# A change to a kernel

A Trainium2 kernel in raw Bass. Each change is traced through the code before it is run; then its result is given, and at the end why.

## The kernel

This version passes the check below.

~~~python
import concourse.bass as bass
from concourse import mybir
from contextlib import ExitStack
def dlrm_tower(nc, dense_rows, ids, picked_ids, gathered_tables, picked_tables,
               w1_chunks, b1_cols, w2, b2_cols, w3_cols, out):
    fp32 = mybir.dt.float32
    fp32r = mybir.dt.float32r
    i32 = mybir.dt.int32
    ALU = mybir.AluOpType
    ACT = mybir.ActivationFunctionType
    P = 128
    FG = len(gathered_tables) - LATE
    FP, B = picked_ids.shape
    F = FG + FP
    D = gathered_tables[0].shape[1]
    T = B // P
    S = 2
    G = P // S
    H = 4 // S
    R = P // H
    Q = S * H
    GH = G // H
    QUADS = []
    TILE_QUADS = []
    for t in range(T):
        features = FG + (LATE if t == 0 else 0)
        QUADS += [(t, list(range(f, min(f + 4, features)))) for f in range(0, features, 4)]
        TILE_QUADS.append(len(QUADS))
    NQ = len(QUADS)
    def looked_up(k):
        return slice(P if k >= FP - LATE else 0, B)
    def how_many(k):
        return B - looked_up(k).start
    GB = 16 // S
    GU = 2 * GB
    U = GH // GU
    DN = dense_rows.shape[0]
    NC = len(CHUNKS)
    PAIR_ROWS = [sum(end - first for step, offset, first, end in chunk) for chunk in CHUNKS]
    DENSE_IN = 2
    DH = DN // DENSE_IN
    ROWS = [n + (DH if c < DENSE_IN else 0) for c, n in enumerate(PAIR_ROWS)]
    N1 = w2.shape[0] // P
    N2 = w2.shape[1] // P
    ORDER = [0, 2, 1, 3]
    V = P
    CH = [t.shape[0] // V for t in picked_tables]
    CM = max(CH)
    WARM_UP = 14
    BY_ACT = [2 if chunks == min(CH) and k > 0 else 3 for k, chunks in enumerate(CH)]
    HOT_SPLIT = 3
    TABLES = 3
    RING = 10
    DUE = [1, 2, 3, 4, 5, 6, 7, 8, 9]
    PROGRESS_AT = [0, 0, 0, 0, 1, 2, 3, 4, 5, 7, 8, 9, 10, 12, 13, 14, 15, 16, 17, 18, 20,
                   21, 22, 23, 24, 25, 26, 27, 28, 29, 30, 31, 32, 33, 34, 35, 36, 37, 38, 39, 40,
                   42, 43, 44, 45, 47, 48, 49, 51, 52, 53, 54, 56, 56, 58, 58, 60, 61, 62, 63, 64, 66]
    DURING_PICKS = len(DUE)
    BY_CHUNK = (0, T - 1)
    L1_SIGNALS = [0, N1, N1 + 2, N1 + 4]
    SP_READS = [(0, 1), (0, 1, 2), (0, 1, 2), (0,)]
    ACT_READS = [(2,), (), (), (1,)]
    POOL_READS = (2,)
    ctx = ExitStack()
    with ctx:
        def sb(name, shape, dt=fp32):
            return ctx.enter_context(nc.sbuf_tensor(name, shape, dt))
        def pb(name, shape, dt=fp32):
            return ctx.enter_context(nc.psum_tensor(name, shape, dt))
        def sem(name):
            return ctx.enter_context(nc.semaphore(name))
        ids_sb = sb("ids_sb", [P, T * FG + LATE], i32)
        pick_ids = sb("pick_ids", [V, TABLES, B], i32)
        row_int = sb("row_int", [V, 2, CM], i32)
        row_no = sb("row_no", [V, 2, CM])
        table = sb("table", [V, TABLES, CM, D])
        parts = sb("parts", [V, 2, 2, CM, D], fp32r)
        hot = sb("hot", [V, 2, CM, B], fp32r)
        ident = sb("ident", [P, P])
        rows = sb("rows", [P, RING, 4, D])
        ET = sb("ET", [P, T, G, F, S])
        gram = sb("gram", [P, 2, S, F, GH])
        zT = sb("zT", [P, T, NC, P])
        w1_sb = sb("w1_sb", [P, NC, N1 * P])
        w2_sb = sb("w2_sb", [P, N1, N2 * P])
        w3_sb = sb("w3_sb", [P, N2])
        b1_sb = sb("b1_sb", [P, N1])
        b2_sb = sb("b2_sb", [P, N2])
        h1 = sb("h1", [P, N1, P])
        h2 = sb("h2", [P, N2, P])
        y_sb = table[0:1, 0, 0:B // D, :].rearrange("o a d -> o (a d)")
        psT = pb("psT", [P, 2, 4, P])
        psG = pb("psG", [P, 2, 2, 512])
        psH = pb("psH", [P, 2, 4, P])
        def h1_psum(t, n):
            return psG[:, n // 2, n % 2, 0:P] if t in BY_CHUNK else psH[:, n // 2, n % 2, :]
        def h2_psum(t, n):
            return psH[:, n, 2, :] if t == T - 1 else psH[:, 0, 2 + n, :]
        def y_psum(t):
            return psH[0:1, 0 if t == T - 1 else 1, 3, :]
        def picked_psum(k):
            if k == FP - 2:
                return psH[:, 0, 0:T - 1, :].rearrange("p t s -> p (t s)")
            return psG[:, 0, 0, 0:B - P] if k == FP - 1 else psG[:, k % 2, 0, :]
        psN = psH[:, 1, 0, 0:2 * CM].rearrange("p (x c) -> p x c", x=2)
        grams = nc.dram_tensor("pair_grams", (T, S, G, F * GH), fp32, kind="Internal").ap()
        ids_in = sem("ids_in")
        banks_zero = sem("banks_zero")
        ident_zero = sem("ident_zero")
        ident_ready = sem("ident_ready")
        w1_in = sem("w1_in")
        w2_in = sem("w2_in")
        small_in = sem("small_in")
        dense_in = sem("dense_in")
        gathered = [sem(f"gathered_{n}") for n in range(NQ)]
        pick_ids_in = [sem(f"pick_ids_in_{k}") for k in range(FP)]
        row_int_ready = sem("row_int_ready")
        row_no_ready = sem("row_no_ready")
        table_in = [sem(f"table_in_{k}") for k in range(FP)]
        distance_ready = sem("distance_ready")
        last_hot_ready = sem("last_hot_ready")
        hot_ready = sem("hot_ready")
        high_ready = sem("high_ready")
        first_half_ready = sem("first_half_ready")
        low_ready = sem("low_ready")
        filled = sem("filled")
        picked = sem("picked")
        progress = sem("progress")
        picked_out = sem("picked_out")
        et_dve = sem("et_dve")
        et_act = sem("et_act")
        multiplied = [sem(f"multiplied_{h}") for h in range(H)]
        gram_dve = sem("gram_dve")
        gram_act = sem("gram_act")
        gram_out = [sem(f"gram_out_{t}") for t in range(T)]
        chunk_in = [[sem(f"chunk_in_{t}_{c}") for c in range(NC)] for t in range(T)]
        l1_done = sem("l1_done")
        l2_done = sem("l2_done")
        l3_done = sem("l3_done")
        h1_dve = sem("h1_dve")
        h1_act = sem("h1_act")
        h2_dve = sem("h2_dve")
        h2_act = sem("h2_act")
        y_ready = sem("y_ready")
        out_done = sem("out_done")
        def write_gram(eng, t, s):
            eng.dma_start(grams[t, s, :, :], gram[s:P:S, t % 2, s, :, :].rearrange("q j g -> q (j g)")
                          ).then_inc(gram_out[t], 16)
        def wait_written(eng, t):
            eng.wait_ge(gram_out[t], 16 * S)
        def read_pairs(eng, t, c):
            r = 0
            for step, offset, first, end in CHUNKS[c]:
                n = end - first
                src = grams[t, :, :, :].rearrange("s (h i) x -> (s h) (i x)", h=H)
                src = src[:, 0:step * GH * end].rearrange("q (m k g) -> k m q g", k=step, g=GH)
                eng.dma_start(zT[r:r + n, t, c, :].rearrange("r (q g) -> r q g", q=Q),
                              src[offset, first:end, :, :]).then_inc(chunk_in[t][c], 16)
                r += n
        def row_number(k, c):
            return row_no[:, int(CH[k] != min(CH)), c:c + 1]
        BY_DVE = [n >= DURING_PICKS and n % 2 == 0 for n in range(NQ)]
        def wait_copied(eng, n):
            if sum(BY_DVE[:n]):
                eng.wait_ge(et_dve, sum(BY_DVE[:n]))
            if n - sum(BY_DVE[:n]):
                eng.wait_ge(et_act, n - sum(BY_DVE[:n]))
        def quad_views(n):
            t, fs = QUADS[n]
            return (ET[:, t, :, fs[0]:fs[-1] + 1, :],
                    psT[:, n % 2, 0:len(fs), :].rearrange("d f (s g) -> d g f s", s=S))
        def unit_views(m, bank):
            t, u = divmod(m, U)
            g = GU * u + GB * bank
            return (gram[:, t % 2, :, :, g:g + GB].rearrange("p s j g -> p g j s"),
                    psG[:, m % 2, bank, 0:GB * S * F].rearrange("p (g j s) -> p g j s", j=F, s=S))
        def units(t):
            return [("unit", U * t + u) for u in range(U)]
        def quads(a, b):
            return [("quad", n) for n in range(a, b)]
        def mlp(t):
            return [("layer1", t), ("layer2", t), ("layer2_end", t)]
        steps = units(0) + [("write", 0), ("prepare", FP - 1), ("pick", FP - 2)] + quads(9, 10) + [("pick", FP - 1)]
        steps += quads(10, 12) + [("read", 0)] + units(1) + [("write", 1), ("layer1", 0)] + quads(12, 13)
        steps += [("layer2", 0), ("layer2_end", 0), ("unit", 2 * U), ("layer3", 0), ("unit", 2 * U + 1), ("write", 2)]
        steps += quads(13, 14) + [("layer1", 1)] + quads(14, 16) + [("layer2", 1), ("layer2_end", 1)]
        steps += quads(16, 17) + [("layer3", 1)] + units(3) + [("write", 3)]
        steps += mlp(2) + [("read", T - 1), ("layer3", T - 2), ("chunk", 0), ("chunk", 1), ("chunk", 2),
                           ("relu1", T - 1), ("layer2", T - 1), ("layer3", T - 1)]
        block = ctx.enter_context(nc.Block())
        @block.sync
        def _(sp):
            sp.dma_start(ids_sb[:, :], ids).then_inc(ids_in, 16)
            for k in range(FP):
                if k >= TABLES:
                    sp.wait_ge(hot_ready, 2 * (k - TABLES + 1))
                    sp.wait_ge(last_hot_ready, k - TABLES + 1)
                if k > 0:
                    sp.dma_start(pick_ids[:, k % TABLES, :], picked_ids[k].partition_broadcast(V)
                                 ).then_inc(pick_ids_in[k], 16)
                if k >= TABLES:
                    sp.wait_ge(low_ready, 2 * (k - TABLES + 1))
                sp.dma_start(table[:, k % TABLES, 0:CH[k], :],
                             picked_tables[k].rearrange("(p c) d -> p c d", c=CH[k])).then_inc(table_in[k], 16)
                if k == TABLES - 1:
                    for c in range(DENSE_IN):
                        sp.dma_start(zT[PAIR_ROWS[c]:ROWS[c], :, c, :],
                                     dense_rows[DH * c:DH * (c + 1), :].rearrange("k (t p) -> k t p", p=P)).then_inc(dense_in, 16)
                    sp.dma_start(b1_sb[:, :], b1_cols).then_inc(small_in, 16)
                    sp.dma_start(b2_sb[:, :], b2_cols).then_inc(small_in, 16)
                    sp.dma_start(w3_sb[:, :], w3_cols).then_inc(small_in, 16)
            sp.wait_ge(hot_ready, 2 * (FP - 1))
            sp.dma_start(w1_sb[:, :, :], w1_chunks).then_inc(w1_in, 16)
            for t in range(T):
                sp.wait_ge(gram_dve, U * (t + 1))
                sp.wait_ge(gram_act, U * (t + 1))
                write_gram(sp, t, 0)
                wait_written(sp, t)
                for c in SP_READS[t]:
                    read_pairs(sp, t, c)
                if t == 0:
                    sp.dma_start(w2_sb[:, :, :], w2.rearrange("(k p) n -> p k n", p=P)).then_inc(w2_in, 16)
            sp.wait_ge(y_ready, T)
            sp.dma_start(out.rearrange("b o -> o b"), y_sb[:, :]).then_inc(out_done, 16)
            sp.wait_ge(out_done, 16)
        @block.gpsimd
        def _(pool):
            pool.memset(ident[:, :], 0.0).then_inc(ident_zero, 1)
            pool.wait_ge(ident_zero, 1)
            pool.affine_select(out=ident[:, :], in_=ident[:, :], compare_op=ALU.not_equal, fill=1.0, base=0,
                               pattern=[[-1, P]], channel_multiplier=1).then_inc(ident_ready, 1)
            for x, chunks in enumerate((min(CH), max(CH))):
                pool.iota(row_int[:, x, :], pattern=[[1, CM]], base=0, channel_multiplier=chunks
                          ).then_inc(row_int_ready, 1)
            pool.wait_ge(row_int_ready, 2)
            pool.wait_ge(ids_in, 16)
            number = 0
            for n in range(NQ):
                t, fs = QUADS[n]
                if n >= RING:
                    pool.wait_ge(filled, n - RING + 1)
                for x, f in enumerate(fs):
                    if PROGRESS_AT[number] > 0:
                        pool.wait_ge(progress, PROGRESS_AT[number])
                    pool.indirect_dma_start(
                        out=rows[:, n % RING, x, :], out_offset=None, in_=gathered_tables[f],
                        in_offset=bass.IndirectOffsetOnAxis(ap=ids_sb[:, number:number + 1], axis=0),
                    ).then_inc(gathered[n], 16)
                    number += 1
            wait_written(pool, T - 1)
            for c in POOL_READS:
                read_pairs(pool, T - 1, c)
        @block.tensor
        def _(pe):
            def transposes(n):
                fs = QUADS[n][1]
                pe.wait_ge(gathered[n], 16 * len(fs))
                if n >= 2:
                    wait_copied(pe, n - 1)
                for x, f in enumerate(fs):
                    last = pe.transpose(psT[:, n % 2, x, :], rows[:, n % RING, x, :], ident[:, :])
                last.then_inc(filled, 1)
            def pick(k):
                if k == FP - 1:
                    pe.wait_ge(gram_dve, 1)
                elif k >= 2:
                    pe.wait_ge(picked_out, k - 1)
                for x, ready in enumerate((high_ready, low_ready)):
                    if k == 0 and x == 0:
                        pe.wait_ge(first_half_ready, 1)
                    elif x == 0:
                        pe.wait_ge(ready, k + 1)
                    for c in range(CH[k]):
                        if x == 1 and c in (0, CH[k] // 2):
                            pe.wait_ge(ready, 2 * k + (1 if c == 0 else 2))
                        if k == 0 and x == 0 and c == CH[k] // 2:
                            pe.wait_ge(high_ready, 1)
                        if x == 0:
                            if c in (0, HOT_SPLIT):
                                pe.wait_ge(hot_ready, 2 * k + (1 if c == 0 else 2))
                            elif c == CH[k] - BY_ACT[k]:
                                pe.wait_ge(last_hot_ready, k + 1)
                        last = pe.matmul(picked_psum(k), parts[:, k % 2, x, c, :], hot[:, k % 2, c, looked_up(k)],
                                         start=x == 0 and c == 0, stop=x == 1 and c == CH[k] - 1)
                        if c == CH[k] // 2 - 1 or c == CH[k] - 1 - x:
                            last.then_inc(progress, 1)
                last.then_inc(picked, 1)
            def product_unit(m):
                t, u = divmod(m, U)
                if u == 0:
                    wait_copied(pe, TILE_QUADS[t])
                if m == 0:
                    pe.wait_ge(picked_out, FP - LATE)
                    pe.wait_ge(banks_zero, 1)
                if m == U:
                    pe.wait_ge(picked_out, FP)
                for bank in range(2):
                    if m >= 2:
                        pe.wait_ge(gram_act if bank else gram_dve, m - 1)
                    for x in range(GB):
                        for h in range(H):
                            group = ET[:, t, GH * h + GU * u + GB * bank + x, :, :].rearrange("d f s -> d (f s)")
                            last = pe.matmul(psG[R * h:R * h + S * F, m % 2, bank, S * F * x:S * F * (x + 1)],
                                             group, group, start=True, stop=True)
                            if x == GB - 1:
                                last.then_inc(multiplied[h], 1)
                            if x == GB // 2 - 1 and h == H - 1:
                                last.then_inc(progress, 1)
            def layer1(t):
                for c in range(NC):
                    pe.wait_ge(chunk_in[t][c], 16 * len(CHUNKS[c]))
                if t > 0:
                    pe.wait_ge(y_ready, t)
                for n in range(N1):
                    for c in range(NC):
                        last = pe.matmul(h1_psum(t, n), w1_sb[0:ROWS[c], c, P * n:P * (n + 1)],
                                         zT[0:ROWS[c], t, c, :], start=c == 0, stop=c == NC - 1)
                        if c == 0:
                            last.then_inc(progress, 1)
                    if n % 2 == 1:
                        last.then_inc(l1_done, 1)
            def layer1_chunk(t, c):
                products = U * (T if t == T - 1 else 2)
                if c == 0 and t == 0:
                    pe.wait_ge(w1_in, 16)
                    pe.wait_ge(dense_in, 16 * DENSE_IN)
                pe.wait_ge(chunk_in[t][c], 16 * len(CHUNKS[c]))
                for n in ORDER if c == NC - 1 else range(N1):
                    if c == 0:
                        pe.wait_ge(gram_act if n % 2 else gram_dve, products - 1 + n // 2)
                    last = pe.matmul(h1_psum(t, n), w1_sb[0:ROWS[c], c, P * n:P * (n + 1)],
                                     zT[0:ROWS[c], t, c, :], start=c == 0, stop=c == NC - 1)
                    if c == NC - 1:
                        last.then_inc(l1_done, 1)
                    elif n == N1 - 1:
                        last.then_inc(progress, 1)
            def layer2(t, outputs):
                if t == 0:
                    pe.wait_ge(w2_in, 16)
                if t not in BY_CHUNK:
                    pe.wait_ge(h1_dve, 2 * (t + 1))
                    order = [(k, n) for n in outputs for k in range(N1)]
                else:
                    order = [(k, n) for n in outputs for k in ORDER]
                first, end = order[0][0], order[-1][0]
                for k, n in order:
                    if n == 0:
                        pe.wait_ge(h1_dve if k < 2 else h1_act, 2 * t + 1 + k % 2)
                    last = pe.matmul(h2_psum(t, n), w2_sb[:, k, P * n:P * (n + 1)], h1[:, k, :],
                                     start=k == first, stop=k == end)
                    if k == end:
                        last.then_inc(l2_done, 1)
                    elif k == first:
                        last.then_inc(progress, 1)
            def layer3(t):
                if t == 0:
                    pe.wait_ge(small_in, 48)
                elif t < T - 1:
                    pe.wait_ge(y_ready, t)
                for k in range(N2):
                    if k == 1 and t == T - 1:
                        pe.wait_ge(h2_act, 1)
                    else:
                        pe.wait_ge(h2_dve, N2 * t + k + 1)
                    last = pe.matmul(y_psum(t), w3_sb[:, k:k + 1], h2[:, k, :], start=k == 0, stop=k == N2 - 1)
                last.then_inc(l3_done, 1)
            pe.wait_ge(ident_ready, 1)
            for x in range(WARM_UP):
                pe.matmul(psH[:, 0, 0, :], ident[:, :], ident[:, :], start=True, stop=True)
            for x in range(FP - LATE):
                pick(x)
                for n in range(DURING_PICKS):
                    if DUE[n] == x:
                        transposes(n)
            for step, x in steps:
                if step == "pick":
                    pick(x)
                elif step == "unit":
                    product_unit(x)
                elif step == "quad":
                    transposes(x)
                elif step == "layer1" and x in BY_CHUNK:
                    for c in range(NC):
                        layer1_chunk(x, c)
                elif step == "layer1":
                    layer1(x)
                elif step == "layer2":
                    layer2(x, range(1 if x < T - 1 else N2))
                elif step == "layer2_end":
                    layer2(x, range(1, N2))
                elif step == "layer3":
                    layer3(x)
                elif step == "chunk":
                    layer1_chunk(T - 1, x)
        @block.vector
        def _(dve):
            def quad_copy(n):
                if BY_DVE[n]:
                    dve.wait_ge(filled, n + 1)
                    dve.tensor_copy(*quad_views(n)).then_inc(et_dve, 1)
            def make_hot(k):
                dve.wait_ge(pick_ids_in[k], 16)
                if k >= 2:
                    dve.wait_ge(picked, k - 1)
                own = CH[k] - BY_ACT[k]
                for first, end in ((0, HOT_SPLIT), (HOT_SPLIT, own)):
                    shape = [V, end - first, how_many(k)]
                    numbers = psN[:, int(CH[k] != min(CH)), first:end]
                    dve.tensor_tensor(hot[:, k % 2, first:end, looked_up(k)], pick_ids[:, k % TABLES, looked_up(k)].unsqueeze(1).to_broadcast(shape),
                                      numbers.unsqueeze(2).to_broadcast(shape), ALU.is_equal).then_inc(hot_ready, 1)
            def split_low(k):
                dve.wait_ge(high_ready, k + 1)
                half = CH[k] // 2
                for first, end in ((0, half), (half, CH[k])):
                    dve.tensor_tensor(parts[:, k % 2, 1, first:end, :], table[:, k % TABLES, first:end, :],
                                      parts[:, k % 2, 0, first:end, :], ALU.subtract).then_inc(low_ready, 1)
            def unit_copies(m):
                if m // U >= 2:
                    wait_written(dve, m // U - 2)
                for h in range(H):
                    dve.wait_ge(multiplied[h], 2 * m + 1)
                dve.tensor_copy(*unit_views(m, 0)).then_inc(gram_dve, 1)
            def relu1(t):
                for n in range(2):
                    dve.wait_ge(l1_done, L1_SIGNALS[t] + 1 + (2 * n if t in BY_CHUNK else 0))
                    dve.tensor_scalar(h1[:, n, :], h1_psum(t, n), b1_sb[:, n:n + 1], 0.0, ALU.add, ALU.max
                                      ).then_inc(h1_dve, 1)
            def relu2(t):
                if t < T - 1:
                    dve.wait_ge(l2_done, N2 * (t + 1))
                else:
                    dve.wait_ge(l2_done, N2 * t + 1)
                for n in range(N2 if t < T - 1 else 1):
                    dve.tensor_scalar(h2[:, n, :], h2_psum(t, n), b2_sb[:, n:n + 1], 0.0, ALU.add, ALU.max
                                      ).then_inc(h2_dve, 1)
            def take_y(t):
                dve.wait_ge(l3_done, t + 1)
                dve.tensor_copy(y_sb[:, P * t:P * (t + 1)], y_psum(t)).then_inc(y_ready, 1)
            dve.memset(psG[:, :, 1, :], 0.0).then_inc(banks_zero, 1)
            dve.wait_ge(row_no_ready, 2)
            for k in range(FP - 1):
                make_hot(k)
                split_low(k)
            dve.wait_ge(small_in, 48)
            for step, x in steps:
                if step == "prepare":
                    make_hot(x)
                    split_low(x)
                elif step == "unit":
                    unit_copies(x)
                elif step == "quad":
                    quad_copy(x)
                elif step in ("layer1", "relu1"):
                    relu1(x)
                elif step == "layer2_end" or step == "layer2" and x == T - 1:
                    relu2(x)
                elif step == "layer3":
                    take_y(x)
        @block.scalar
        def _(act):
            def quad_copy(n):
                if not BY_DVE[n]:
                    act.wait_ge(filled, n + 1)
                    act.copy(*quad_views(n)).then_inc(et_act, 1)
            def pick_copy(k):
                act.wait_ge(picked, k + 1)
                tiles = how_many(k) // P
                act.copy(ET[:, T - tiles:T, :, F - 1 - k, :], picked_psum(k).rearrange("d (t s g) -> d t g s", t=tiles, s=S)
                         ).then_inc(picked_out, 1)
            def split_high(k):
                act.wait_ge(table_in[k], 16)
                if k >= 2:
                    act.wait_ge(picked, k - 1)
                half = CH[k] // 2
                if k == 0:
                    act.copy(parts[:, k % 2, 0, 0:half, :], table[:, k % TABLES, 0:half, :]).then_inc(first_half_ready, 1)
                    act.copy(parts[:, k % 2, 0, half:CH[k], :], table[:, k % TABLES, half:CH[k], :]).then_inc(high_ready, 1)
                else:
                    act.copy(parts[:, k % 2, 0, 0:CH[k], :], table[:, k % TABLES, 0:CH[k], :]).then_inc(high_ready, 1)
            def make_last_hot(k, first=0, end=None):
                act.wait_ge(pick_ids_in[k], 16)
                for c in range(CH[k] - BY_ACT[k], CH[k])[first:end]:
                    act.activation(hot[:, k % 2, c, looked_up(k)], pick_ids[:, k % TABLES, looked_up(k)], ACT.Abs, bias=row_number(k, c),
                                   scale=-1.0).then_inc(distance_ready, 1)
            def finish_last_hot(k):
                act.wait_ge(distance_ready, sum(BY_ACT[:k + 1]))
                last = hot[:, k % 2, CH[k] - BY_ACT[k]:CH[k], looked_up(k)]
                act.activation(last, last, ACT.Relu, bias=1.0, scale=-1.0).then_inc(last_hot_ready, 1)
            def unit_copies(m):
                if m // U >= 2:
                    wait_written(act, m // U - 2)
                for h in range(H):
                    act.wait_ge(multiplied[h], 2 * m + 2)
                act.copy(*unit_views(m, 1)).then_inc(gram_act, 1)
            def write_half(t):
                act.wait_ge(gram_dve, U * (t + 1))
                act.wait_ge(gram_act, U * (t + 1))
                write_gram(act, t, 1)
            def read_half(t):
                wait_written(act, t)
                for c in ACT_READS[t]:
                    read_pairs(act, t, c)
            def relu1(t):
                for n in range(2, 4):
                    act.wait_ge(l1_done, L1_SIGNALS[t] + 2 + (2 * (n - 2) if t in BY_CHUNK else 0))
                    act.activation(h1[:, n, :], h1_psum(t, n), ACT.Relu, bias=b1_sb[:, n:n + 1]).then_inc(h1_act, 1)
            def last_relu2():
                act.wait_ge(l2_done, N2 * T)
                act.activation(h2[:, 1, :], h2_psum(T - 1, 1), ACT.Relu, bias=b2_sb[:, 1:2]).then_inc(h2_act, 1)
            act.dma_start(pick_ids[:, 0, :], picked_ids[0].partition_broadcast(V)).then_inc(pick_ids_in[0], 16)
            act.wait_ge(row_int_ready, 2)
            act.copy(row_no[:, :, :], row_int[:, :, :]).then_inc(row_no_ready, 1)
            act.copy(psN, row_int[:, :, :]).then_inc(row_no_ready, 1)
            act.wait_ge(row_no_ready, 2)
            make_last_hot(0, 0, 2)
            split_high(0)
            make_last_hot(0, 2)
            finish_last_hot(0)
            for x in range(FP - LATE):
                split_high(x + 1)
                make_last_hot(x + 1)
                if x + 1 < FP - LATE:
                    finish_last_hot(x + 1)
                pick_copy(x)
                if x + 1 == FP - LATE:
                    finish_last_hot(x + 1)
                for n in range(DURING_PICKS):
                    if DUE[n] == x:
                        quad_copy(n)
            split_high(FP - 1)
            act.wait_ge(small_in, 48)
            for step, x in steps:
                if step == "prepare":
                    make_last_hot(x)
                elif step == "pick":
                    pick_copy(x)
                    if x + 1 < FP:
                        finish_last_hot(x + 1)
                elif step == "unit":
                    unit_copies(x)
                elif step == "quad":
                    quad_copy(x)
                elif step == "write":
                    write_half(x)
                elif step == "read":
                    read_half(x)
                elif step in ("layer1", "relu1"):
                    relu1(x)
                elif step == "layer2" and x == T - 1:
                    last_relu2()
def feature_order(sizes, picked):
    by_size = sorted(range(len(sizes)), key=lambda f: (-sizes[f], f))
    gather, pick = by_size[:-picked], by_size[-picked:]
    return gather, pick[::-1]
def chunk_rows(features, n_dense):
    n = len(features)
    def pair(i, j):
        a, b = sorted((features[i], features[j]))
        return a * n - a * (a + 1) // 2 + b - a - 1
    chunks = [[pair(*divmod(step * m + offset, n)) for step, offset, first, end in chunk for m in range(first, end)]
              for chunk in CHUNKS]
    for c in range(2):
        chunks[c] += [n * (n - 1) // 2 + x for x in range(n_dense // 2 * c, n_dense // 2 * (c + 1))]
    return [c + [-1] * (128 - len(c)) for c in chunks]
PICKED = 12
LATE = 2
CHUNKS = [[(7, 1, 0, 104), (28, 7, 0, 13)], [(7, 2, 0, 104), (28, 7, 13, 26)], [(7, 3, 0, 104), (28, 14, 0, 13)]]
def kernel(**inputs):
    import numpy as np
    import concourse.bacc as bacc
    from concourse.bass_utils import run_bass_kernel_spmd
    def columns(v):
        return np.ascontiguousarray(np.asarray(v).reshape(-1, 128).T)
    ids = np.asarray(inputs["ids"])
    n_dense = inputs["dense_ctx"].shape[1]
    gather, pick = feature_order([inputs[f"tbl_{f}"].shape[0] for f in range(ids.shape[1])], PICKED)
    w1 = np.asarray(inputs["W_top1"])
    w1_chunks = np.zeros((128, len(CHUNKS), w1.shape[1]), w1.dtype)
    for c, chunk in enumerate(chunk_rows(gather + pick[::-1], n_dense)):
        for p, row in enumerate(chunk):
            if row >= 0:
                w1_chunks[p, c] = w1[row]
    gathered = gather + pick[:-1 - LATE:-1]
    arrays = {
        "in_dense": np.ascontiguousarray(np.asarray(inputs["dense_ctx"]).T),
        "in_ids": np.ascontiguousarray(np.concatenate([ids[:128, gathered]] + [ids[b:b + 128, gather] for b in range(128, len(ids), 128)], 1)),
        "in_picked_ids": np.ascontiguousarray(ids[:, pick].T),
        "in_w1": w1_chunks,
        "in_b1": columns(inputs["b_top1"]),
        "in_w2": np.ascontiguousarray(inputs["W_top2"]),
        "in_b2": columns(inputs["b_top2"]),
        "in_w3": columns(inputs["W_top3"]),
    }
    for f in gather + pick:
        table = np.asarray(inputs[f"tbl_{f}"])
        if f in pick:
            table = np.concatenate([table, np.zeros((-len(table) % 128, table.shape[1]), table.dtype)])
        arrays[f"in_tbl_{f}"] = np.ascontiguousarray(table)
    nc = bacc.Bacc("TRN2", target_bir_lowering=False, num_devices=1)
    aps = {name: nc.dram_tensor(name, a.shape, mybir.dt.from_np(a.dtype), kind="ExternalInput").ap()
           for name, a in arrays.items()}
    out = nc.dram_tensor("out_y", (ids.shape[0], 1), mybir.dt.float32, kind="ExternalOutput").ap()
    dlrm_tower(nc, aps["in_dense"], aps["in_ids"], aps["in_picked_ids"],
               [aps[f"in_tbl_{f}"] for f in gathered], [aps[f"in_tbl_{f}"] for f in pick],
               aps["in_w1"], aps["in_b1"], aps["in_w2"], aps["in_b2"], aps["in_w3"], out)
    r = run_bass_kernel_spmd(nc, [arrays], core_ids=[0])
    return r.results[0]["out_y"]
~~~

## The check

Each version is built for the chip and then run in the instruction-level simulator with its race detector on. The run must end, and the outputs must be finite and agree with the reference within bounds. A version can fail by a data race, a semaphore race, a deadlock, NaN or inf, wrong values, a read of memory that it has not written, or a refusal by the build. The simulator fills memory that was never written with NaN and refuses most reads of bytes that still belong to an earlier tile.

## Change 1, to the kernel above

~~~diff
--- before.py
+++ after.py
@@ -2,7 +2,7 @@
 from concourse import mybir
 from contextlib import ExitStack
 def dlrm_tower(nc, dense_rows, ids, picked_ids, gathered_tables, picked_tables,
-               w1_chunks, b1_cols, w2, b2_cols, w3_cols, out):
+               w1_chunks, b1_cols, w2, b2_cols, b2_row, w3_cols, w3_row, out):
     fp32 = mybir.dt.float32
     fp32r = mybir.dt.float32r
     i32 = mybir.dt.int32
@@ -86,18 +86,25 @@
         w3_sb = sb("w3_sb", [P, N2])
         b1_sb = sb("b1_sb", [P, N1])
         b2_sb = sb("b2_sb", [P, N2])
-        h1 = sb("h1", [P, N1, P])
+        h1 = sb("h1", [P, 2, N1, P])
         h2 = sb("h2", [P, N2, P])
-        y_sb = table[0:1, 0, 0:B // D, :].rearrange("o a d -> o (a d)")
+        b2_rows = sb("b2_rows", [P, N2 * P])
+        w3_rows = sb("w3_rows", [P, N2 * P])
+        h2_rows = sb("h2_rows", [P, N2 * P])
+        y_cols = sb("y_cols", [P, T - 1])
+        y_rows = sb("y_rows", [T - 1, P])
+        y_sb = table[0:1, 0, 0, 0:P]
         psT = pb("psT", [P, 2, 4, P])
         psG = pb("psG", [P, 2, 2, 512])
         psH = pb("psH", [P, 2, 4, P])
         def h1_psum(t, n):
             return psG[:, n // 2, n % 2, 0:P] if t in BY_CHUNK else psH[:, n // 2, n % 2, :]
-        def h2_psum(t, n):
-            return psH[:, n, 2, :] if t == T - 1 else psH[:, 0, 2 + n, :]
-        def y_psum(t):
-            return psH[0:1, 0 if t == T - 1 else 1, 3, :]
+        def h2_rows_psum(t):
+            return (psT[:, t % 2, 0:2, :] if t else psH[:, 0, 2:4, :]).rearrange("p n s -> p (n s)")
+        def last_h2_psum(n):
+            return psH[:, n, 2, :]
+        y_psum = psH[0:1, 0, 3, :]
+        y_rows_psum = psT[0:T - 1, 1, 0, :]
         def picked_psum(k):
             if k == FP - 2:
                 return psH[:, 0, 0:T - 1, :].rearrange("p t s -> p (t s)")
@@ -139,6 +146,10 @@
         l3_done = sem("l3_done")
         h1_dve = sem("h1_dve")
         h1_act = sem("h1_act")
+        rows_added = sem("rows_added")
+        y_cols_ready = sem("y_cols_ready")
+        y_turned = sem("y_turned")
+        y_rows_ready = sem("y_rows_ready")
         h2_dve = sem("h2_dve")
         h2_act = sem("h2_act")
         y_ready = sem("y_ready")
@@ -169,24 +180,27 @@
             t, fs = QUADS[n]
             return (ET[:, t, :, fs[0]:fs[-1] + 1, :],
                     psT[:, n % 2, 0:len(fs), :].rearrange("d f (s g) -> d g f s", s=S))
-        def unit_views(m, bank):
+        def copied_by_dve(t):
+            return U * (t + 1) + (1 if t == T - 1 else 0)
+        def unit_pieces(m):
+            if m < U * T - 1:
+                return [(0, GB, psG[:, m % 2, 0, :]), (GB, GU, psG[:, m % 2, 1, :])]
+            return [(0, GB, psG[:, 1, 0, :]), (GB, GB + GB // 2, psG[:, 1, 1, :]),
+                    (GB + GB // 2, GU, psT[:, 1, :, :].rearrange("p f s -> p (f s)"))]
+        def unit_views(m, piece):
             t, u = divmod(m, U)
-            g = GU * u + GB * bank
-            return (gram[:, t % 2, :, :, g:g + GB].rearrange("p s j g -> p g j s"),
-                    psG[:, m % 2, bank, 0:GB * S * F].rearrange("p (g j s) -> p g j s", j=F, s=S))
+            first, end, bank = unit_pieces(m)[piece]
+            return (gram[:, t % 2, :, :, GU * u + first:GU * u + end].rearrange("p s j g -> p g j s"),
+                    bank[:, 0:S * F * (end - first)].rearrange("p (g j s) -> p g j s", j=F, s=S))
         def units(t):
             return [("unit", U * t + u) for u in range(U)]
         def quads(a, b):
             return [("quad", n) for n in range(a, b)]
-        def mlp(t):
-            return [("layer1", t), ("layer2", t), ("layer2_end", t)]
         steps = units(0) + [("write", 0), ("prepare", FP - 1), ("pick", FP - 2)] + quads(9, 10) + [("pick", FP - 1)]
         steps += quads(10, 12) + [("read", 0)] + units(1) + [("write", 1), ("layer1", 0)] + quads(12, 13)
-        steps += [("layer2", 0), ("layer2_end", 0), ("unit", 2 * U), ("layer3", 0), ("unit", 2 * U + 1), ("write", 2)]
-        steps += quads(13, 14) + [("layer1", 1)] + quads(14, 16) + [("layer2", 1), ("layer2_end", 1)]
-        steps += quads(16, 17) + [("layer3", 1)] + units(3) + [("write", 3)]
-        steps += mlp(2) + [("read", T - 1), ("layer3", T - 2), ("chunk", 0), ("chunk", 1), ("chunk", 2),
-                           ("relu1", T - 1), ("layer2", T - 1), ("layer3", T - 1)]
+        steps += [("layer2", 0)] + units(2) + [("write", 2)] + quads(13, 14) + [("layer1", 1)] + quads(14, 17)
+        steps += units(3) + [("write", 3), ("layer1", 2), ("layer2", 1), ("layer2", 2), ("read", T - 1), ("turn", 0)]
+        steps += [("chunk", 0), ("chunk", 1), ("chunk", 2), ("relu1", T - 1), ("last_layer2", 0), ("last_layer3", 0)]
         block = ctx.enter_context(nc.Block())
         @block.sync
         def _(sp):
@@ -209,10 +223,12 @@
                     sp.dma_start(b1_sb[:, :], b1_cols).then_inc(small_in, 16)
                     sp.dma_start(b2_sb[:, :], b2_cols).then_inc(small_in, 16)
                     sp.dma_start(w3_sb[:, :], w3_cols).then_inc(small_in, 16)
+                    sp.dma_start(b2_rows[:, :], b2_row.partition_broadcast(P)).then_inc(small_in, 16)
+                    sp.dma_start(w3_rows[:, :], w3_row.partition_broadcast(P)).then_inc(small_in, 16)
             sp.wait_ge(hot_ready, 2 * (FP - 1))
             sp.dma_start(w1_sb[:, :, :], w1_chunks).then_inc(w1_in, 16)
             for t in range(T):
-                sp.wait_ge(gram_dve, U * (t + 1))
+                sp.wait_ge(gram_dve, copied_by_dve(t))
                 sp.wait_ge(gram_act, U * (t + 1))
                 write_gram(sp, t, 0)
                 wait_written(sp, t)
@@ -220,9 +236,11 @@
                     read_pairs(sp, t, c)
                 if t == 0:
                     sp.dma_start(w2_sb[:, :, :], w2.rearrange("(k p) n -> p k n", p=P)).then_inc(w2_in, 16)
-            sp.wait_ge(y_ready, T)
-            sp.dma_start(out.rearrange("b o -> o b"), y_sb[:, :]).then_inc(out_done, 16)
-            sp.wait_ge(out_done, 16)
+            sp.wait_ge(y_rows_ready, 1)
+            sp.dma_start(out[0:B - P, :].rearrange("(t p) o -> t (p o)", p=P), y_rows[:, :]).then_inc(out_done, 16)
+            sp.wait_ge(y_ready, 1)
+            sp.dma_start(out[B - P:B, :].rearrange("p o -> o p"), y_sb).then_inc(out_done, 16)
+            sp.wait_ge(out_done, 32)
         @block.gpsimd
         def _(pool):
             pool.memset(ident[:, :], 0.0).then_inc(ident_zero, 1)
@@ -294,23 +312,26 @@
                     pe.wait_ge(banks_zero, 1)
                 if m == U:
                     pe.wait_ge(picked_out, FP)
-                for bank in range(2):
-                    if m >= 2:
-                        pe.wait_ge(gram_act if bank else gram_dve, m - 1)
-                    for x in range(GB):
+                for piece, (first, end, bank) in enumerate(unit_pieces(m)):
+                    if m >= 2 and piece < 2:
+                        pe.wait_ge(gram_act if piece else gram_dve, m - 1)
+                    for x in range(end - first):
                         for h in range(H):
-                            group = ET[:, t, GH * h + GU * u + GB * bank + x, :, :].rearrange("d f s -> d (f s)")
-                            last = pe.matmul(psG[R * h:R * h + S * F, m % 2, bank, S * F * x:S * F * (x + 1)],
+                            group = ET[:, t, GH * h + GU * u + first + x, :, :].rearrange("d f s -> d (f s)")
+                            last = pe.matmul(bank[R * h:R * h + S * F, S * F * x:S * F * (x + 1)],
                                              group, group, start=True, stop=True)
-                            if x == GB - 1:
+                            if x == end - first - 1:
                                 last.then_inc(multiplied[h], 1)
-                            if x == GB // 2 - 1 and h == H - 1:
+                            if x == GB // 2 - 1 and h == H - 1 and piece < 2 and end - first == GB:
                                 last.then_inc(progress, 1)
             def layer1(t):
                 for c in range(NC):
                     pe.wait_ge(chunk_in[t][c], 16 * len(CHUNKS[c]))
-                if t > 0:
-                    pe.wait_ge(y_ready, t)
+                if t == 1:
+                    pe.wait_ge(rows_added, 1)
+                if t == 2:
+                    pe.wait_ge(h1_dve, 4)
+                    pe.wait_ge(h1_act, 4)
                 for n in range(N1):
                     for c in range(NC):
                         last = pe.matmul(h1_psum(t, n), w1_sb[0:ROWS[c], c, P * n:P * (n + 1)],
@@ -334,36 +355,36 @@
                         last.then_inc(l1_done, 1)
                     elif n == N1 - 1:
                         last.then_inc(progress, 1)
-            def layer2(t, outputs):
+            def layer2_rows(t):
                 if t == 0:
                     pe.wait_ge(w2_in, 16)
-                if t not in BY_CHUNK:
-                    pe.wait_ge(h1_dve, 2 * (t + 1))
-                    order = [(k, n) for n in outputs for k in range(N1)]
-                else:
-                    order = [(k, n) for n in outputs for k in ORDER]
-                first, end = order[0][0], order[-1][0]
-                for k, n in order:
-                    if n == 0:
-                        pe.wait_ge(h1_dve if k < 2 else h1_act, 2 * t + 1 + k % 2)
-                    last = pe.matmul(h2_psum(t, n), w2_sb[:, k, P * n:P * (n + 1)], h1[:, k, :],
-                                     start=k == first, stop=k == end)
-                    if k == end:
+                if t == 1:
+                    pe.wait_ge(gram_dve, copied_by_dve(T - 1))
+                pe.wait_ge(h1_dve, 2 * (t + 1))
+                for k in range(N1):
+                    if k >= 2:
+                        pe.wait_ge(h1_act, 2 * t + 1 + k % 2)
+                    last = pe.matmul(h2_rows_psum(t), h1[:, t % 2, k, :], w2_sb[:, k, :], start=k == 0, stop=k == N1 - 1)
+                    if k == N1 - 1:
                         last.then_inc(l2_done, 1)
-                    elif k == first:
+                    elif k != 1:
                         last.then_inc(progress, 1)
-            def layer3(t):
-                if t == 0:
-                    pe.wait_ge(small_in, 48)
-                elif t < T - 1:
-                    pe.wait_ge(y_ready, t)
+            def last_layer2():
+                for n in range(N2):
+                    for k in ORDER:
+                        if n == 0:
+                            pe.wait_ge(h1_dve if k < 2 else h1_act, 2 * (T - 1) + 1 + k % 2)
+                        last = pe.matmul(last_h2_psum(n), w2_sb[:, k, P * n:P * (n + 1)], h1[:, (T - 1) % 2, k, :],
+                                         start=k == ORDER[0], stop=k == ORDER[-1])
+                    last.then_inc(l2_done, 1)
+            def last_layer3():
                 for k in range(N2):
-                    if k == 1 and t == T - 1:
-                        pe.wait_ge(h2_act, 1)
-                    else:
-                        pe.wait_ge(h2_dve, N2 * t + k + 1)
-                    last = pe.matmul(y_psum(t), w3_sb[:, k:k + 1], h2[:, k, :], start=k == 0, stop=k == N2 - 1)
+                    pe.wait_ge(h2_act if k else h2_dve, 1)
+                    last = pe.matmul(y_psum, w3_sb[:, k:k + 1], h2[:, k, :], start=k == 0, stop=k == N2 - 1)
                 last.then_inc(l3_done, 1)
+            def turn_y():
+                pe.wait_ge(y_cols_ready, T - 1)
+                pe.transpose(y_rows_psum, y_cols[:, :], ident[:, :]).then_inc(y_turned, 1)
             pe.wait_ge(ident_ready, 1)
             for x in range(WARM_UP):
                 pe.matmul(psH[:, 0, 0, :], ident[:, :], ident[:, :], start=True, stop=True)
@@ -385,11 +406,14 @@
                 elif step == "layer1":
                     layer1(x)
                 elif step == "layer2":
-                    layer2(x, range(1 if x < T - 1 else N2))
-                elif step == "layer2_end":
-                    layer2(x, range(1, N2))
-                elif step == "layer3":
-                    layer3(x)
+                    layer2_rows(x)
+                elif step == "turn":
+                    turn_y()
+                elif step == "last_layer2":
+                    last_layer2()
+                elif step == "last_layer3":
+                    pe.wait_ge(small_in, 80)
+                    last_layer3()
                 elif step == "chunk":
                     layer1_chunk(T - 1, x)
         @block.vector
@@ -420,28 +444,38 @@
                 for h in range(H):
                     dve.wait_ge(multiplied[h], 2 * m + 1)
                 dve.tensor_copy(*unit_views(m, 0)).then_inc(gram_dve, 1)
+                if m == U * T - 1:
+                    for h in range(H):
+                        dve.wait_ge(multiplied[h], 2 * m + 3)
+                    dve.tensor_copy(*unit_views(m, 2)).then_inc(gram_dve, 1)
             def relu1(t):
                 for n in range(2):
                     dve.wait_ge(l1_done, L1_SIGNALS[t] + 1 + (2 * n if t in BY_CHUNK else 0))
-                    dve.tensor_scalar(h1[:, n, :], h1_psum(t, n), b1_sb[:, n:n + 1], 0.0, ALU.add, ALU.max
+                    dve.tensor_scalar(h1[:, t % 2, n, :], h1_psum(t, n), b1_sb[:, n:n + 1], 0.0, ALU.add, ALU.max
                                       ).then_inc(h1_dve, 1)
-            def relu2(t):
-                if t < T - 1:
-                    dve.wait_ge(l2_done, N2 * (t + 1))
-                else:
-                    dve.wait_ge(l2_done, N2 * t + 1)
-                for n in range(N2 if t < T - 1 else 1):
-                    dve.tensor_scalar(h2[:, n, :], h2_psum(t, n), b2_sb[:, n:n + 1], 0.0, ALU.add, ALU.max
-                                      ).then_inc(h2_dve, 1)
-            def take_y(t):
-                dve.wait_ge(l3_done, t + 1)
-                dve.tensor_copy(y_sb[:, P * t:P * (t + 1)], y_psum(t)).then_inc(y_ready, 1)
+            def finish_rows(t):
+                dve.wait_ge(l2_done, t + 1)
+                if t > 0:
+                    dve.wait_ge(y_cols_ready, t)
+                dve.tensor_tensor(h2_rows[:, :], h2_rows_psum(t), b2_rows[:, :], ALU.add).then_inc(rows_added, 1)
+                dve.wait_ge(rows_added, t + 1)
+                dve.scalar_tensor_tensor(h2_rows[:, :], h2_rows[:, :], 0.0, w3_rows[:, :], ALU.max, ALU.mult,
+                                         accum_out=y_cols[:, t:t + 1]).then_inc(y_cols_ready, 1)
+            def take_rows():
+                dve.wait_ge(y_turned, 1)
+                dve.tensor_copy(y_rows[:, :], y_rows_psum).then_inc(y_rows_ready, 1)
+            def last_relu2():
+                dve.wait_ge(l2_done, T)
+                dve.tensor_scalar(h2[:, 0, :], last_h2_psum(0), b2_sb[:, 0:1], 0.0, ALU.add, ALU.max).then_inc(h2_dve, 1)
+            def take_y():
+                dve.wait_ge(l3_done, 1)
+                dve.tensor_copy(y_sb, y_psum).then_inc(y_ready, 1)
             dve.memset(psG[:, :, 1, :], 0.0).then_inc(banks_zero, 1)
             dve.wait_ge(row_no_ready, 2)
             for k in range(FP - 1):
                 make_hot(k)
                 split_low(k)
-            dve.wait_ge(small_in, 48)
+            dve.wait_ge(small_in, 80)
             for step, x in steps:
                 if step == "prepare":
                     make_hot(x)
@@ -452,10 +486,14 @@
                     quad_copy(x)
                 elif step in ("layer1", "relu1"):
                     relu1(x)
-                elif step == "layer2_end" or step == "layer2" and x == T - 1:
-                    relu2(x)
-                elif step == "layer3":
-                    take_y(x)
+                elif step == "layer2":
+                    finish_rows(x)
+                elif step == "turn":
+                    take_rows()
+                elif step == "last_layer2":
+                    last_relu2()
+                elif step == "last_layer3":
+                    take_y()
         @block.scalar
         def _(act):
             def quad_copy(n):
@@ -493,7 +531,7 @@
                     act.wait_ge(multiplied[h], 2 * m + 2)
                 act.copy(*unit_views(m, 1)).then_inc(gram_act, 1)
             def write_half(t):
-                act.wait_ge(gram_dve, U * (t + 1))
+                act.wait_ge(gram_dve, copied_by_dve(t))
                 act.wait_ge(gram_act, U * (t + 1))
                 write_gram(act, t, 1)
             def read_half(t):
@@ -503,10 +541,10 @@
             def relu1(t):
                 for n in range(2, 4):
                     act.wait_ge(l1_done, L1_SIGNALS[t] + 2 + (2 * (n - 2) if t in BY_CHUNK else 0))
-                    act.activation(h1[:, n, :], h1_psum(t, n), ACT.Relu, bias=b1_sb[:, n:n + 1]).then_inc(h1_act, 1)
+                    act.activation(h1[:, t % 2, n, :], h1_psum(t, n), ACT.Relu, bias=b1_sb[:, n:n + 1]).then_inc(h1_act, 1)
             def last_relu2():
-                act.wait_ge(l2_done, N2 * T)
-                act.activation(h2[:, 1, :], h2_psum(T - 1, 1), ACT.Relu, bias=b2_sb[:, 1:2]).then_inc(h2_act, 1)
+                act.wait_ge(l2_done, T + 1)
+                act.activation(h2[:, 1, :], last_h2_psum(1), ACT.Relu, bias=b2_sb[:, 1:2]).then_inc(h2_act, 1)
             act.dma_start(pick_ids[:, 0, :], picked_ids[0].partition_broadcast(V)).then_inc(pick_ids_in[0], 16)
             act.wait_ge(row_int_ready, 2)
             act.copy(row_no[:, :, :], row_int[:, :, :]).then_inc(row_no_ready, 1)
@@ -528,7 +566,7 @@
                     if DUE[n] == x:
                         quad_copy(n)
             split_high(FP - 1)
-            act.wait_ge(small_in, 48)
+            act.wait_ge(small_in, 80)
             for step, x in steps:
                 if step == "prepare":
                     make_last_hot(x)
@@ -546,7 +584,7 @@
                     read_half(x)
                 elif step in ("layer1", "relu1"):
                     relu1(x)
-                elif step == "layer2" and x == T - 1:
+                elif step == "last_layer2":
                     last_relu2()
 def feature_order(sizes, picked):
     by_size = sorted(range(len(sizes)), key=lambda f: (-sizes[f], f))
@@ -589,7 +627,9 @@
         "in_b1": columns(inputs["b_top1"]),
         "in_w2": np.ascontiguousarray(inputs["W_top2"]),
         "in_b2": columns(inputs["b_top2"]),
+        "in_b2_row": np.ascontiguousarray(np.asarray(inputs["b_top2"]).reshape(-1)),
         "in_w3": columns(inputs["W_top3"]),
+        "in_w3_row": np.ascontiguousarray(np.asarray(inputs["W_top3"]).reshape(-1)),
     }
     for f in gather + pick:
         table = np.asarray(inputs[f"tbl_{f}"])
@@ -602,6 +642,6 @@
     out = nc.dram_tensor("out_y", (ids.shape[0], 1), mybir.dt.float32, kind="ExternalOutput").ap()
     dlrm_tower(nc, aps["in_dense"], aps["in_ids"], aps["in_picked_ids"],
                [aps[f"in_tbl_{f}"] for f in gathered], [aps[f"in_tbl_{f}"] for f in pick],
-               aps["in_w1"], aps["in_b1"], aps["in_w2"], aps["in_b2"], aps["in_w3"], out)
+               aps["in_w1"], aps["in_b1"], aps["in_w2"], aps["in_b2"], aps["in_b2_row"], aps["in_w3"], aps["in_w3_row"], out)
     r = run_bass_kernel_spmd(nc, [arrays], core_ids=[0])
     return r.results[0]["out_y"]
~~~

### Trace

1. The hunks in order.
   - Signature: adds `b2_row`, `w3_row`.
   - Buffers: `h1` gets two slots. New are `b2_rows`, `w3_rows`, `h2_rows`, `y_cols`, `y_rows`; `y_sb` shrinks to 128 values. PSUM views: `h2_rows_psum`, `last_h2_psum`, `y_psum`, `y_rows_psum`.
   - Four semaphores: `rows_added`, `y_cols_ready`, `y_turned`, `y_rows_ready`.
   - `unit_pieces` gives the last unit a third piece in psT bank 1; `copied_by_dve`; `steps` is reordered.
   - SP: two more `small_in` DMAs, a new gram count, two output DMAs.
   - PE: `product_unit`, `layer1` waits, `layer2_rows`, `last_layer2`, `last_layer3`, `turn_y`.
   - DVE: third copy of the last unit, `finish_rows`, `take_rows`, `last_relu2`, `take_y`. ACT: new counts and `h1` slot.
   - Host: two flat row arrays.

2. Constants. `TILE_QUADS` needs NQ = 17, since steps end at quad 16; PROGRESS_AT has 21+20+21 = 62 entries = (FG+2)+3·FG, so FG = 15 and F = 27. T = 4, S = 2, H = 2, GH = 32, GB = 8, GU = 16, U = 2. A full piece is 8·54 = 432 fp32, a half piece 216; both fit a 512-value bank. N1 = 4, N2 = 2, D = 128. psT is two banks, psG four, psH two.

3. Last unit, m = 7. Pieces are groups 0–8 in psG[1,0], 8–12 in psG[1,1], 12–16 in psT bank 1. `gram` columns are `GU * u + first` to `GU * u + end`, so 16..32 is covered without overlap. `multiplied[h]` stands at 14 after units 0–6, then reaches 15, 16, 17. DVE waits 15, ACT 16, DVE again 17. The matching counts are right, and the Trainium skill's TensorE page says MATMULs complete in program order.

4. Is psT bank 1 free when piece 2 is written, given `piece < 2` skips a wait? Unit 6 runs `wait_copied(pe, TILE_QUADS[3])`, 17 quads: 4 by DVE (10, 12, 14, 16) and 13 by ACT. Every reader of psT is finished. Does the DVE copy, which covers all 128 partitions, read unwritten rows 54–63 and 118–127? Odd quads transposed 128-partition blocks into the first columns earlier, so 216 columns hold finite values. Those rows are not selected by the pair offsets.

5. Gram completion: `gram_dve` ends at 9, `gram_act` at 8. SP and ACT wait `copied_by_dve(3)` = 9 before writing tile 3. For t = 2 the count is 6, met by units 0–5. The slot `gram[:, 1]` is reused only after `wait_written(dve, 1)`, which precedes both of DVE's unit-7 copies.

6. `progress`, needed up to 66 by the last gather. Ten picks give 40; units 0 and 1 give 44; picks 10 and 11 give 52; units 2 and 3 give 56; `layer1_chunk(0, ·)` 58; `layer2_rows(0)` signals at k = 0 and 2, so 60; units 4 and 5 give 64; `layer1(1)` gives 68. Quad 13 needs at most 53, and quads 14–16 at most 66, after `layer1(1)`. No starvation there.

7. psG between layer 1 of tile 0 and unit 4. Unit 4 waits only `gram_dve`/`gram_act` ≥ 3, so what protects the relu reads of psG? `layer2_rows(0)` precedes it on PE and waits `h1_dve` ≥ 2 and `h1_act` ≥ 1, then 2. All four reads are done.

8. psH. `layer2_rows(0)` writes psH bank 0, whose picked values were copied by `picked_out` ≥ FP in unit 2. `finish_rows(0)` reads it after `l2_done` ≥ 1, and `layer1(1)` waits `rows_added` ≥ 1 before rewriting that bank. `layer1(2)` waits `h1_dve` and `h1_act` ≥ 4, the reads of tile 1. Bank 1's psN was last read by DVE in `prepare`, before `finish_rows(0)` on that engine, whose increment PE has seen.

9. h1 slots. Tile 2 reuses slot 0, tile 3 slot 1. `relu1(2)` waits `l1_done` ≥ 7 or 8; those come from matmuls after `layer2_rows(0)`. `relu1(3)` waits counts from 9, raised by `chunk` matmuls after `layer2_rows(1)`. Completion order on PE closes both.

10. psT as layer-2 output: tile 1 in bank 1, tile 2 in bank 0. Tile 1 waits `gram_dve` ≥ 9, hence after the piece-2 copy. Bank 0 last held quad 16, already copied. PE writes bank 0 while DVE reads bank 1, so no shared bank. `turn_y` writes bank 1 after `y_cols_ready` ≥ 3, past all `finish_rows`.

11. Layer-2 algebra: stationary `h1[:, slot, k, :]` is features × samples, moving `w2_sb[:, k, :]` is features × 256, giving samples × 256. One group with start at k = 0; no other group is open in that bank, so the clearing of written bits harms nothing.

12. `finish_rows`: the add takes one PSUM and one SBUF input, which is allowed. The same-engine read-after-write of `h2_rows` is ordered by `rows_added` ≥ t+1, as the VectorE page requires. Then max with 0 and multiply by w3 accumulates into one column of `y_cols`. The reuse of `h2_rows` waits `y_cols_ready` ≥ t. Whether `accum_out` sums here is left to the builder; the Trainium skill does not say which reduction this builder chooses. This stays the main uncertainty. Both SBUF inputs start at partition 0.

13. Turn: `y_cols` [128, 3] with identity gives [3, 128] in psT partitions 0–2; all three columns were written. DVE copies it after `y_turned`; SP stores rows 0–383 after `y_rows_ready`. Row t of `"(t p) o -> t (p o)"` is tile t. The last tile goes to rows 384–511.

14. Tail. `l2_done` is 3 after the row tiles, 4 and 5 after `last_layer2`; DVE waits 4, ACT 5, outputs in psH banks 0 and 1. `last_layer3` writes psH bank 0 after `h2_dve` ≥ 1, so DVE's read there is done; ACT reads bank 1. `y_sb` aliases table slot 0, last used by k = 9, whose readers finished long before.

15. Remaining counts: five `small_in` DMAs give 80, and all waits ask 80; two output DMAs give 32. Could the new order deadlock? `layer1(2)` needs chunks of tile 2, which SP reads after units 4 and 5 and ACT's `write 2`, both earlier. `layer2_rows(1)` needs DVE's ninth copy, earlier in DVE's list. ACT's `write 3` needs only that copy. SP and Pool then read tile 3. No cycle.

16. Space: growth is 2048 + 3·1024 + 12 + 512 = 5644 bytes per partition. The total depends on CM, and the table sizes are not printed. Without CM the sum is about 121,700 bytes; each chunk adds 7,696, so CM up to 11 fits in about 208 KiB. The `BY_ACT` and `HOT_SPLIT` values suggest fewer chunks.

17. Weighing. No data race, count mismatch or cycle appears. The riskiest access is the psT bank 1 reuse by unit 7, closed by `wait_copied(pe, TILE_QUADS[t])` and by `gram_dve` ≥ `copied_by_dve(T - 1)` afterwards. Residual risks are the reduction of `accum_out` and the unprinted CM. The forecast is a pass.

Verdict before the run: it passes the check (chance of passing: 85 in 100).

### Result

The version passed the check. It also gave the right result on a Trainium2 chip.

## Why change 1 passed

A near version failed with a data race:

~~~text
PsumBankConflict: PSUM bank conflict (core 0): DVE READ(psG) and the earlier Activation READ(psG) both use PSUM bank 5, partitions 0-31, and nothing orders them: the earlier instruction is Activation instruction #101 and engine DVE is only synchronized with Activation instructions through #99.
Prior Instruction I-1592 : ACT TensorCopy wait:S[multiplied_1]>=16 out=[dt.float32@gram_set+1752:[[3456, 128], [1, 4], [32, 27], [864, 2]]] in=[dt.float32@psG_set+1536:[[2048, 128], [1, 216]]]  update:S[gram_act]++1
[cut]
~~~

From that version to this one (the hunks that bear on the fault; 3 others are left out):

~~~diff
--- before.py
+++ after.py
@@ -183,9 +183,14 @@
         def copied_by_dve(t):
             return U * (t + 1) + (1 if t == T - 1 else 0)
-        def unit_views(m, bank, first=0, end=GB):
+        def unit_pieces(m):
+            if m < U * T - 1:
+                return [(0, GB, psG[:, m % 2, 0, :]), (GB, GU, psG[:, m % 2, 1, :])]
+            return [(0, GB, psG[:, 1, 0, :]), (GB, GB + GB // 2, psG[:, 1, 1, :]),
+                    (GB + GB // 2, GU, psT[:, 1, :, :].rearrange("p f s -> p (f s)"))]
+        def unit_views(m, piece):
             t, u = divmod(m, U)
-            g = GU * u + GB * bank
-            return (gram[:, t % 2, :, :, g + first:g + end].rearrange("p s j g -> p g j s"),
-                    psG[:, m % 2, bank, S * F * first:S * F * end].rearrange("p (g j s) -> p g j s", j=F, s=S))
+            first, end, bank = unit_pieces(m)[piece]
+            return (gram[:, t % 2, :, :, GU * u + first:GU * u + end].rearrange("p s j g -> p g j s"),
+                    bank[:, 0:S * F * (end - first)].rearrange("p (g j s) -> p g j s", j=F, s=S))
         def units(t):
             return [("unit", U * t + u) for u in range(U)]
@@ -308,15 +313,15 @@
                 if m == U:
                     pe.wait_ge(picked_out, FP)
-                for bank in range(2):
-                    if m >= 2:
-                        pe.wait_ge(gram_act if bank else gram_dve, m - 1)
-                    for x in range(GB):
+                for piece, (first, end, bank) in enumerate(unit_pieces(m)):
+                    if m >= 2 and piece < 2:
+                        pe.wait_ge(gram_act if piece else gram_dve, m - 1)
+                    for x in range(end - first):
                         for h in range(H):
-                            group = ET[:, t, GH * h + GU * u + GB * bank + x, :, :].rearrange("d f s -> d (f s)")
-                            last = pe.matmul(psG[R * h:R * h + S * F, m % 2, bank, S * F * x:S * F * (x + 1)],
+                            group = ET[:, t, GH * h + GU * u + first + x, :, :].rearrange("d f s -> d (f s)")
+                            last = pe.matmul(bank[R * h:R * h + S * F, S * F * x:S * F * (x + 1)],
                                              group, group, start=True, stop=True)
-                            if x == GB - 1:
+                            if x == end - first - 1:
                                 last.then_inc(multiplied[h], 1)
-                            if x == GB // 2 - 1 and h == H - 1:
+                            if x == GB // 2 - 1 and h == H - 1 and piece < 2 and end - first == GB:
                                 last.then_inc(progress, 1)
             def layer1(t):
@@ -442,6 +447,6 @@
                 if m == U * T - 1:
                     for h in range(H):
-                        dve.wait_ge(multiplied[h], 2 * m + 2)
-                    dve.tensor_copy(*unit_views(m, 1, GB // 2)).then_inc(gram_dve, 1)
+                        dve.wait_ge(multiplied[h], 2 * m + 3)
+                    dve.tensor_copy(*unit_views(m, 2)).then_inc(gram_dve, 1)
             def relu1(t):
                 for n in range(2):
@@ -523,5 +530,5 @@
                 for h in range(H):
                     act.wait_ge(multiplied[h], 2 * m + 2)
-                act.copy(*unit_views(m, 1, 0, GB // 2 if m == U * T - 1 else GB)).then_inc(gram_act, 1)
+                act.copy(*unit_views(m, 1)).then_inc(gram_act, 1)
             def write_half(t):
                 act.wait_ge(gram_dve, copied_by_dve(t))
~~~

The version passed the check and gave the right result on the chip. The easiest place to break is the last unit, m = 7, where DVE and ACT both evacuate the products.

In the near version ACT copied groups 0 to 4 of `psG[:, 1, 1]` and DVE copied groups 4 to 8 of the same bank (`unit_views(m, 1, GB // 2)`). Both waited for `multiplied[h]` ≥ 2·7 + 2 = 16, the value in the message, so one event released both readers and nothing ordered them. The message names ACT's 216-column read in bank 5, which is `psG[:, 1, 1]` if psT holds the first two banks. The DVE side is likely the second `tensor_copy`; its instruction is not printed. The columns are disjoint, but the message's rule goes by bank and partitions. The Trainium skill's PSUM page agrees: a ScalarE read with a VectorE read in one bank × quadrant collides. The near version on a chip: not run.

Here `unit_pieces` puts the third piece in `psT[:, 1, :, :]`, so DVE reads `psG[:, 1, 0]` and psT while ACT alone reads `psG[:, 1, 1]`. `wait_copied(pe, TILE_QUADS[t])` frees psT earlier, and `gram_dve` ≥ 9 holds `layer2_rows(1)` until DVE's copy of the third piece.

The trace in hindsight. The forecast was right. Steps 3, 4 and 10 decided it: piece placement, the psT release and the later reuse of bank 1. They list separate banks per piece but never ask whether DVE and ACT read one bank together, the fault of the near version; step 17 ranks the PE reuse of psT instead.
Step 15 is false at "ACT's `write 3` needs only that copy": `write_half(3)` also waits `gram_act` ≥ 8, met by ACT's own earlier copies. Its reader list also leaves out ACT, which reads chunk 1 of tile 3.
Step 7 is false at "Unit 4 waits only": unit 4 also runs `wait_copied(pe, TILE_QUADS[2])`; its conclusion holds.
Step 12's doubt over `accum_out` is settled: it sums. Step 16 left CM open, since the table sizes are not printed; the build shows that it fits.

To carry over. When a change splits one PSUM bank's evacuation between VectorE and ScalarE, check whether both reads can run at once in the same bank and quadrant, even on disjoint columns. If a piece moves to another bank to avoid that, check that bank's earlier readers and its next writer.
